# Layout of the split q and k rows: DRAM scratch, its stores and loads, and the per-head selectors of the attention part

A Trainium2 kernel in raw Bass, reviewed for correctness before it was run.

## The reference

~~~python
import numpy as np
import jax
import jax.numpy as jnp
def _softmax(x, axis=-1):
    return jax.nn.softmax(x, axis=axis)
def _gelu(x):
    return jax.nn.gelu(x, approximate=True)
def _silu(x):
    return jax.nn.silu(x)
def _sigmoid(x):
    return jax.nn.sigmoid(x)
def _layernorm(x, axis=-1, eps=1e-05):
    m = jnp.mean(x, axis=axis, keepdims=True)
    v = jnp.var(x, axis=axis, keepdims=True)
    return (x - m) / jnp.sqrt(v + eps)
def _scatter_add(tgt, idx, src, axis=0):
    return tgt.at[idx].add(src)
def _segment_sum(src, seg, n):
    return jax.ops.segment_sum(src, seg, n)
kernel_name = 'mk_vit_tower_d1_tok_img256_r4_ec7b78'
def setup_inputs(seed: int=0):
    np.random.seed(seed)
    _w = jnp.asarray
    def _rec_inputs():
        import jax
        import jax.numpy as jnp
        _rk = jax.random.key(seed)
        x = -0.000392918 + 0.999932 * jax.random.normal(jax.random.fold_in(_rk, 1), (16, 1, 128, 512), jnp.float32)
        return x
    x = _rec_inputs()
    def _L0_tok_setup():
        import jax, jax.numpy as jnp
        import numpy as np
        PATCH = 8
        EMBED = 64
        N_MELS = 128
        N_FRAMES = 512
        BATCH = 64
        NUM_PATCHES = N_MELS // PATCH * (N_FRAMES // PATCH)
        key = jax.random.key(seed)
        k1, k2, k3, k4 = jax.random.split(key, 4)
        x = jax.random.normal(k1, (BATCH, 1, N_MELS, N_FRAMES), dtype=jnp.float32)
        W = jax.random.normal(k2, (EMBED, PATCH * PATCH), dtype=jnp.float32) * (1.0 / np.sqrt(PATCH * PATCH))
        b = jax.random.normal(k3, (EMBED,), dtype=jnp.float32) * 0.01
        pos_embed = jax.random.normal(k4, (1, NUM_PATCHES, EMBED), dtype=jnp.float32) * 0.02
        return {'x': x, 'W': W, 'b': b, 'pos_embed': pos_embed}
    _L0_tok_all = _L0_tok_setup()
    _L0_tok_in = {k: v for k, v in _L0_tok_all.items() if k in ('W', 'b', 'pos_embed')}
    del _L0_tok_all
    def _L0_attn_setup():
        import jax, jax.numpy as jnp
        import numpy as np
        H = 8
        key = jax.random.key(seed)
        ks = jax.random.split(key, 10)
        B, N, D, E = (1, 1024, 64, 16384)
        s = 0.02
        return {'x': jax.random.normal(ks[0], (B, N, D), jnp.float32), 'edge_index': jax.random.randint(ks[1], (2, E), 0, N, jnp.int32), 'edge_attr': jax.random.normal(ks[2], (E, 3), jnp.float32), 'Wq': jax.random.normal(ks[3], (D, D), jnp.float32) * s, 'bq': jnp.zeros((D,), jnp.float32), 'Wk': jax.random.normal(ks[4], (D, D), jnp.float32) * s, 'bk': jnp.zeros((D,), jnp.float32), 'Wv': jax.random.normal(ks[5], (D, D), jnp.float32) * s, 'bv': jnp.zeros((D,), jnp.float32), 'Wo': jax.random.normal(ks[6], (D, D), jnp.float32) * s, 'bo': jnp.zeros((D,), jnp.float32), 'We': jax.random.normal(ks[7], (3, H), jnp.float32) * s, 'be': jnp.zeros((H,), jnp.float32)}
    _L0_attn_all = _L0_attn_setup()
    _L0_attn_in = {k: v for k, v in _L0_attn_all.items() if k in ('edge_index', 'edge_attr', 'Wq', 'bq', 'Wk', 'bk', 'Wv', 'bv', 'Wo', 'bo', 'We', 'be')}
    del _L0_attn_all
    def _L0_ffn_setup():
        import jax, jax.numpy as jnp
        import numpy as np
        NUM_EXPERTS = 8
        TOP_K = 2
        B, S, D = (8, 2048, 64)
        def _moe(tokens, router_w, w1, b1, w2, b2):
            N = tokens.shape[0]
            E = router_w.shape[0]
            logits = tokens.astype(jnp.float32) @ router_w.astype(jnp.float32).T
            probs = jax.nn.softmax(logits, axis=-1)
            rw, re = jax.lax.top_k(probs, TOP_K)
            if TOP_K > 1:
                rw = rw / jnp.maximum(rw.sum(-1, keepdims=True), 1e-12)
            rw = rw.astype(tokens.dtype)
            combine = jnp.zeros((N, E), tokens.dtype).at[jnp.arange(N)[:, None], re].set(rw)
            out = tokens
            for e in range(E):
                h = jax.nn.gelu(tokens @ w1[e] + b1[e], approximate=False)
                y = h @ w2[e] + b2[e]
                out = out + combine[:, e:e + 1] * y
            return out
        key = jax.random.key(seed)
        ks = jax.random.split(key, 4)
        scale = 1.0 / np.sqrt(D).astype(np.float32)
        return {'input_embeddings': jax.random.normal(ks[0], (B, S, D), jnp.float32), 'router_w': jax.random.normal(ks[1], (NUM_EXPERTS, D), jnp.float32) * scale, 'w1': jax.random.normal(ks[2], (NUM_EXPERTS, D, D), jnp.float32) * scale, 'b1': jnp.zeros((NUM_EXPERTS, D), jnp.float32), 'w2': jax.random.normal(ks[3], (NUM_EXPERTS, D, D), jnp.float32) * scale, 'b2': jnp.zeros((NUM_EXPERTS, D), jnp.float32)}
    _L0_ffn_all = _L0_ffn_setup()
    _L0_ffn_in = {k: v for k, v in _L0_ffn_all.items() if k in ('router_w', 'w1', 'b1', 'w2', 'b2')}
    del _L0_ffn_all
    return {'x': x, 'L0_tok_W': _L0_tok_in['W'], 'L0_tok_b': _L0_tok_in['b'], 'L0_tok_pos_embed': _L0_tok_in['pos_embed'], 'L0_attn_edge_index': _L0_attn_in['edge_index'], 'L0_attn_edge_attr': _L0_attn_in['edge_attr'], 'L0_attn_Wq': _L0_attn_in['Wq'], 'L0_attn_bq': _L0_attn_in['bq'], 'L0_attn_Wk': _L0_attn_in['Wk'], 'L0_attn_bk': _L0_attn_in['bk'], 'L0_attn_Wv': _L0_attn_in['Wv'], 'L0_attn_bv': _L0_attn_in['bv'], 'L0_attn_Wo': _L0_attn_in['Wo'], 'L0_attn_bo': _L0_attn_in['bo'], 'L0_attn_We': _L0_attn_in['We'], 'L0_attn_be': _L0_attn_in['be'], 'L0_ffn_router_w': _L0_ffn_in['router_w'], 'L0_ffn_w1': _L0_ffn_in['w1'], 'L0_ffn_b1': _L0_ffn_in['b1'], 'L0_ffn_w2': _L0_ffn_in['w2'], 'L0_ffn_b2': _L0_ffn_in['b2']}
def reference(x, L0_tok_W, L0_tok_b, L0_tok_pos_embed, L0_attn_edge_index, L0_attn_edge_attr, L0_attn_Wq, L0_attn_bq, L0_attn_Wk, L0_attn_bk, L0_attn_Wv, L0_attn_bv, L0_attn_Wo, L0_attn_bo, L0_attn_We, L0_attn_be, L0_ffn_router_w, L0_ffn_w1, L0_ffn_b1, L0_ffn_w2, L0_ffn_b2):
    import jax
    import jax.numpy as jnp
    def _L0_tok_ref(x, W, b, pos_embed):
        import jax, jax.numpy as jnp
        import numpy as np
        PATCH = 8
        EMBED = 64
        N_MELS = 128
        N_FRAMES = 512
        BATCH = 64
        NUM_PATCHES = N_MELS // PATCH * (N_FRAMES // PATCH)
        B = x.shape[0]
        mp, fp = (N_MELS // PATCH, N_FRAMES // PATCH)
        xs = x[:, 0]
        patches = xs.reshape(B, mp, PATCH, fp, PATCH).transpose(0, 1, 3, 2, 4).reshape(B, mp * fp, PATCH * PATCH)
        emb = jnp.einsum('bnk,ek->bne', patches, W) + b
        return emb + pos_embed
    def _L0_attn_ref(x, edge_index, edge_attr, Wq, bq, Wk, bk, Wv, bv, Wo, bo, We, be):
        import jax, jax.numpy as jnp
        import numpy as np
        H = 8
        B, N, D = x.shape
        hd = D // H
        q = (x @ Wq + bq).reshape(B, N, H, hd)
        k = (x @ Wk + bk).reshape(B, N, H, hd)
        v = (x @ Wv + bv).reshape(B, N, H, hd)
        scores = jnp.einsum('bihd,bjhd->bhij', q, k) / jnp.sqrt(jnp.asarray(hd, x.dtype))
        eb = edge_attr @ We + be
        edge_tgt = edge_index[1]
        col_bias = jnp.zeros((H, N), x.dtype).at[:, edge_tgt].set(eb.T)
        scores = scores + col_bias[None, :, None, :]
        attn = jax.nn.softmax(scores, axis=-1)
        out = jnp.einsum('bhij,bjhd->bihd', attn, v).reshape(B, N, D)
        return out @ Wo + bo
    def _L0_ffn_ref(input_embeddings, router_w, w1, b1, w2, b2):
        import jax, jax.numpy as jnp
        import numpy as np
        NUM_EXPERTS = 8
        TOP_K = 2
        B, S, D = (8, 2048, 64)
        def _moe(tokens, router_w, w1, b1, w2, b2):
            N = tokens.shape[0]
            E = router_w.shape[0]
            logits = tokens.astype(jnp.float32) @ router_w.astype(jnp.float32).T
            probs = jax.nn.softmax(logits, axis=-1)
            rw, re = jax.lax.top_k(probs, TOP_K)
            if TOP_K > 1:
                rw = rw / jnp.maximum(rw.sum(-1, keepdims=True), 1e-12)
            rw = rw.astype(tokens.dtype)
            combine = jnp.zeros((N, E), tokens.dtype).at[jnp.arange(N)[:, None], re].set(rw)
            out = tokens
            for e in range(E):
                h = jax.nn.gelu(tokens @ w1[e] + b1[e], approximate=False)
                y = h @ w2[e] + b2[e]
                out = out + combine[:, e:e + 1] * y
            return out
        b, s, d = input_embeddings.shape
        tokens = input_embeddings.reshape(b * s, d)
        return _moe(tokens, router_w, w1, b1, w2, b2).reshape(b, s, d)
    h = _L0_tok_ref(x, L0_tok_W, L0_tok_b, L0_tok_pos_embed)
    h = h + _L0_attn_ref(_layernorm(h, axis=-1), L0_attn_edge_index, L0_attn_edge_attr, L0_attn_Wq, L0_attn_bq, L0_attn_Wk, L0_attn_bk, L0_attn_Wv, L0_attn_bv, L0_attn_Wo, L0_attn_bo, L0_attn_We, L0_attn_be)
    h = h + _L0_ffn_ref(_layernorm(h, axis=-1), L0_ffn_router_w, L0_ffn_w1, L0_ffn_b1, L0_ffn_w2, L0_ffn_b2)
    return h
_drawn_inputs = setup_inputs
def setup_inputs(seed=0):
    import zlib
    import numpy as np
    out = dict(_drawn_inputs(seed))
    spreads = {'L0_attn_bq': (0.0, 0.8),
     'L0_attn_bk': (0.0, 0.8),
     'L0_attn_bv': (0.0, 0.286),
     'L0_attn_bo': (0.0, 0.1),
     'L0_attn_be': (0.0, 0.8),
     'L0_ffn_b1': (0.0, 0.327),
     'L0_ffn_b2': (0.0, 0.1)}
    factors = {'L0_attn_edge_attr': 8.0,
     'L0_attn_Wq': 8.0,
     'L0_attn_Wk': 8.0,
     'L0_attn_Wv': 8.0,
     'L0_attn_We': 8.0}
    for name, (base, spread) in spreads.items():
        noise = np.random.default_rng([zlib.crc32(name.encode()), seed]).standard_normal(out[name].shape)
        drawn = base * np.exp(spread * noise) if base else spread * noise
        out[name] = jnp.asarray(drawn.astype(out[name].dtype))
    for name, factor in factors.items():
        out[name] = (out[name] * factor).astype(out[name].dtype)
    return out
~~~

## The kernel before

This version passed the check below.

Parts that the change does not touch are left out, as marked.

~~~python
import concourse.bass as bass
from concourse import mybir
from contextlib import ExitStack
F32 = mybir.dt.float32
BF16 = mybir.dt.bfloat16
I32 = mybir.dt.int32
ALU = mybir.AluOpType
ACT = mybir.ActivationFunctionType
AX = mybir.AxisListType
P = 128
NB = 16
T = 1024
D = 64
H = 8
HD = D // H
NCH = T // P
E = 16384
EC = E // P
NX = 8
EPS = 1e-5
BANK = 512
PARTS = 3
PART_ROWS = PARTS * PARTS * HD
BIAS_ROW = PART_ROWS
SHIFT_ROW = PART_ROWS + PARTS
SCORE_ROWS = SHIFT_ROW + PARTS
QUADS = 2 * 2 * NCH
BLOCKS = 2 * QUADS
GROUPS = 4
LAG = 2
SCORE_BUFS = 3
PROB_BUFS = 8
EVAC_SLOTS = {8 * g + 7 + LAG: g for g in range(3)}
LAST_EVAC_SLOT = LAG - 1
AUX_SLOTS = {2: ["embed"], 5: ["out_proj"], 9: ["norm_t0"], 10: ["norm_t1"], 11: ["qk0"], 12: ["qk1"],
             13: ["v"], 18: ["sq"], 22: ["post_t0"], 23: ["post_t1"], 24: ["router"], 25: ["flag"],
             30: ["combine_t"]}
PREP = ["embed", "norm_t0", "norm_t1", "qk0", "qk1", "v", "sq", "flag"]
POST = ["out_proj", "post_t0", "post_t1", "router", "combine_t"]
ROUTER_EXP_BLOCK = 53
COMBINE_SLOT = 25
RQ_LIMIT = 31.0
TINY = 1e-30
SECOND = 64
Q_ROWS = SECOND + H
ds = bass.ds
FB_UNITS = 4 * NCH
def steps_of(slot, prep, post):
    return [s for s in AUX_SLOTS.get(slot, []) if (prep and s in PREP) or (post and s in POST)]
def aux_order(prep, post):
    return [s for slot in range(QUADS) for s in steps_of(slot, prep, post)]
def aux_base(b):
    if isinstance(b, int) and b == 0:
        return len(PREP)
    return (len(PREP) + len(POST)) * b + (2 * len(PREP) - len(PREP) - len(POST))
def attention(nc, pool, io, psum, scratch):
    KA, QA, H_all, bmax, ident, ident_bf = (pool[k] for k in ("KA", "QA", "H_all", "bmax", "ident", "ident_bf"))
    parts_d, shift_d, fb_d = scratch["parts"], scratch["shift"], scratch["fb"]
    x2T_d, cT_d = scratch["x2T"], scratch["cT"]
    ctx = ExitStack()
    with ctx:
        def sb(name, shape, dt):
            return ctx.enter_context(nc.sbuf_tensor(name, shape, dt))
        def sem(name):
            return ctx.enter_context(nc.semaphore(name))
        w_tok = sb("w_tok", [D, D], F32)
        w_qk = sb("w_qk", [D, 2 * D], F32)
        w_v = sb("w_v", [D, D], F32)
        w_o = sb("w_o", [P, D], F32)
        w_r = sb("w_r", [D, NX], F32)
        posb = sb("posb", [P, NCH, D], F32)
        tok_b = sb("tok_b", [P, D], F32)
        b_v = sb("b_v", [P, D], F32)
# ... lines 74 to 77 left out
        ones8 = sb("ones8", [H, 1], F32)
        lower = sb("lower", [P, NX, NX], F32)
        neg_half = sb("neg_half", [P, NCH], F32)
        half = sb("half", [H, 1], F32)
# ... lines 82 to 90 left out
        qk_rest = sb("qk_rest", [P, T], F32)
        qk_parts = sb("qk_parts", [P, PARTS, T], BF16)
        squares = sb("squares", [P, T], BF16)
        v_new = sb("v_new", [P, NCH, D], F32)
# ... lines 95 to 102 left out
        excess = sb("excess", [H, 1], F32)
        shift = sb("shift", [Q_ROWS, BANK], F32)
        shift_rest = sb("shift_rest", [Q_ROWS, BANK], F32)
        shift_parts = sb("shift_parts", [Q_ROWS, PARTS, BANK], BF16)
        flags = sb("flags", [1, NB], I32)
        VA = sb("VA", [P, NCH, H, 32], F32)
# ... lines 109 to 111 left out
        def score_buf(i):
            return psum[:, 2 * BANK * i:2 * BANK * (i + 1)]
        def buf_of(k):
            return 1 if k == BLOCKS - 1 else k % SCORE_BUFS
        def last_use(k):
            return max(j for j in range(k - BLOCKS, k) if buf_of(j % BLOCKS) == buf_of(k))
        o_acc = psum[:, 6 * BANK:7 * BANK]
        aux = psum[:, 7 * BANK:8 * BANK]
# ... lines 120 to 137 left out
        flag_ready = sem("flag_ready")
        parts_stored = sem("parts_stored")
        shift_stored = sem("shift_stored")
        aug_loaded = [sem("aug_loaded_0"), sem("aug_loaded_1")]
        va_ready = sem("va_ready")
        scored = sem("scored")
# ... lines 144 to 148 left out
        p_rstd_ready = sem("p_rstd_ready")
        x2_ready = sem("x2_ready")
        x2T_stored = sem("x2T_stored")
        router_exped = sem("router_exped")
        comb_ready = sem("comb_ready")
        cT_stored = sem("cT_stored")
        prep_chain = sem("prep_chain")
        post_chain = sem("post_chain")
        evac_chain = sem("evac_chain")
        fb_scored = sem("fb_scored")
        fb_maxed = sem("fb_maxed")
        fb_chain = sem("fb_chain")
        fb_moved = sem("fb_moved")
        WEIGHTS = 8
        EDGE_CHAIN = 28
        AUG_DMAS = 2 * PARTS * PARTS + 1
        FB_SCORED, FB_MAXED, FB_MOVED, FB_CHAIN = FB_UNITS + 1, FB_UNITS + 1, 32, 4
        PREP_CHAIN, POST_CHAIN, EVAC_CHAIN = 16, 20, 6
        EVAC_BASE = (0, 1, 2, 4, EVAC_CHAIN)
        def later(b):
            return not (isinstance(b, int) and b == 0)
        def alone(eng):
            eng.sem_inc(stood_alone, 1)
        def all_batches(eng, body):
            body(0, True, False)
            with eng.Fori(1, NB - 1) as b:
                body(b, False, False)
            body(NB - 1, False, True)
        def sync_steps(sp):
            def load_x(bp):
                sp.dma_start(xT[:, :], io["xT"][bp, :, :]).then_inc(x_loaded, 16)
            def store_parts(bp):
                sp.wait_ge(parts_ready, bp + 1)
                sp.dma_start(parts_d.rearrange("a r i -> r a i"), qk_parts[:, :, :]).then_inc(parts_stored, 16)
                sp.wait_ge(parts_stored, 16 * (bp + 1))
                alone(sp)
            def store_shift(bp):
                sp.wait_ge(shift_ready, bp + 1)
                for n in range(2):
                    sp.dma_start(shift_d[:, :, n * BANK:(n + 1) * BANK].rearrange("a h i -> h a i"),
                                 shift_parts[n * SECOND:n * SECOND + H, :, :]).then_inc(shift_stored, 16)
                sp.wait_ge(shift_stored, 32 * (bp + 1))
                alone(sp)
            def load_rows(hg):
                rows = slice(32 * hg, 32 * hg + 32)
                krows = slice(D + 32 * hg, D + 32 * hg + 32)
                hs = slice(4 * hg, 4 * hg + 4)
                for a in range(PARTS):
                    r = 24 * a
                    for c in range(PARTS):
                        sp.dma_start(QA[r + 8 * c:r + 8 * c + HD, hs, :],
                                     parts_d[a, rows, :].rearrange("(h d) i -> d h i", d=HD)
                                     ).then_inc(aug_loaded[hg], 16)
                        sp.dma_start(KA[r + 8 * c:r + 8 * c + HD, hs, :],
                                     parts_d[c, krows, :].rearrange("(h d) i -> d h i", d=HD)
                                     ).then_inc(aug_loaded[hg], 16)
            def load_shift(hg):
                hs = slice(4 * hg, 4 * hg + 4)
                sp.dma_start(QA[SHIFT_ROW:SHIFT_ROW + PARTS, hs, :], shift_d[:, hs, :]).then_inc(aug_loaded[hg], 16)
            return load_x, store_parts, store_shift, load_rows, load_shift
        def pool_steps(g):
            def prep_rstd(bp):
                g.wait_ge(var_ready, bp + 1)
                g.tensor_tensor(rstd[:, :], ve[:, :], neg_half[:, :], ALU.pow).then_inc(rstd_ready, 1)
            def prep_rq(bp):
                g.wait_ge(rq2_ready, bp + 1)
                g.tensor_tensor(rq[:, :], rq2[:, :], half[:, :], ALU.pow).then_inc(rq_ready, 1)
            def copy_v(hg):
                hs = slice(4 * hg, 4 * hg + 4)
                src = v_new[:, :, 32 * hg:32 * hg + 32].rearrange("p c (h d) -> p c h d", d=HD)
                g.tensor_copy(VA[:, :, hs, 0:HD], src).then_inc(va_ready, 1)
            return prep_rstd, prep_rq, copy_v
        def vector_steps(v):
            def chain(sem, base, total):
# ... lines 223 to 227 left out
                def close():
                    assert count[0] == total, (count[0], total)
                return link, close
            def layernorm(src, stats_, mv_, ve_, centred_, rstd_, dst, link, ready, rstd_done, count, out_sem):
                for c in range(NCH):
                    last = v.bn_stats(stats_[:, c, :], src(c))
                link(last)
                alone(v)
# ... lines 236 to 238 left out
                v.tensor_scalar(ve_[:, :], mv_[:, :, 1], EPS, None, ALU.add).then_inc(ready, 1)
                link(v.tensor_tensor(centred_[:, :, :], src(None),
                                     mv_[:, :, 0:1].broadcast_to([P, NCH, D]), ALU.subtract))
                v.wait_ge(rstd_done, count)
                return v.tensor_tensor(dst[:, :, :], centred_[:, :, :],
                                       rstd_[:, :].unsqueeze(2).broadcast_to([P, NCH, D]),
                                       ALU.mult).then_inc(out_sem, 1)
            def prep_step(step, bp, filled, st):
                if step == "embed":
                    st["link"], st["close"] = chain(prep_chain, PREP_CHAIN * bp, PREP_CHAIN)
                link, close = st["link"], st["close"]
                v.wait_ge(aux_filled, filled)
                if step == "embed":
                    v.tensor_tensor(H_all[:, ds(bp * NCH, NCH), :], aux.rearrange("p (c e) -> p c e", e=D),
                                    posb[:, :, :], ALU.add).then_inc(aux_drained, 1)
                    v.wait_ge(aux_drained, filled)
                    alone(v)
                    layernorm(lambda c: H_all[:, ds(bp * NCH + c, 1), :] if c is not None
                              else H_all[:, ds(bp * NCH, NCH), :], stats, mv, ve, centred, rstd, xn, link, var_ready, rstd_ready, bp + 1, xn_ready)
                elif step in ("norm_t0", "norm_t1"):
                    n = int(step[-1])
                    v.tensor_copy(xnT[:, n * BANK:(n + 1) * BANK], aux[0:D, :]).then_inc(aux_drained, 1)
                elif step in ("qk0", "qk1"):
                    n = int(step[-1])
                    v.tensor_scalar(qk[:, n * BANK:(n + 1) * BANK], aux, b_qk[:, 0:1], scale_qk[:, 0:1],
                                    ALU.add, ALU.mult).then_inc(aux_drained, 1)
                elif step == "v":
                    if later(bp):
                        v.wait_ge(va_ready, 2 * bp)
                    v.tensor_tensor(v_new[:, :, :], aux.rearrange("p (c e) -> p c e", e=D),
                                    b_v[:, :].unsqueeze(1).broadcast_to([P, NCH, D]),
                                    ALU.add).then_inc(aux_drained, 1)
                    v.wait_ge(aux_drained, filled)
                    if later(bp):
                        v.wait_ge(parts_stored, 16 * bp)
                    link(v.tensor_copy(qk_parts[:, 0, :], qk[:, :]))
                    link(v.tensor_tensor(qk_rest[:, :], qk[:, :], qk_parts[:, 0, :], ALU.subtract))
                    v.tensor_tensor(squares[:, :], qk_parts[:, 0, :], qk_parts[:, 0, :],
                                    ALU.mult).then_inc(squares_ready, 1)
                    link(v.tensor_copy(qk_parts[:, 1, :], qk_rest[:, :]))
                    v.tensor_tensor(qk_parts[:, 2, :], qk_rest[:, :], qk_parts[:, 1, :],
                                    ALU.subtract).then_inc(parts_ready, 1)
                elif step == "sq":
                    v.tensor_copy(sq[:, :], aux)
                    v.reduce_max(sq_max[:, :], aux, AX.X).then_inc(aux_drained, 1)
                    v.wait_ge(aux_drained, filled)
                    alone(v)
                    v.tensor_copy(sq_moved[:, 0:1], sq_max[SECOND:SECOND + H, :])
                    v.tensor_copy(sq_moved[:, 1:2], sq_max[32:32 + H, :])
                    link(v.tensor_copy(sq_moved[:, 2:3], sq_max[32 + SECOND:32 + SECOND + H, :]))
# ... lines 289 to 292 left out
                    link(v.reciprocal(coef[0:H, 1:2], coef[0:H, 0:1]))
                    v.wait_ge(rq_ready, bp + 1)
                    v.tensor_scalar(excess[:, :], rq[:, :], RQ_LIMIT, None, ALU.is_gt
                                    ).then_inc(excess_ready, 1)
# ... lines 297 to 299 left out
                    link(v.tensor_copy(coef[SECOND:SECOND + H, 2:4], coef[0:H, 2:4]))
                    link(v.tensor_scalar(shift[:, :], sq[0:Q_ROWS, :], coef[0:Q_ROWS, 3:4],
                                         coef[0:Q_ROWS, 2:3], ALU.mult, ALU.subtract))
                    if later(bp):
                        v.wait_ge(shift_stored, 32 * bp)
                    link(v.tensor_copy(shift_parts[:, 0, :], shift[:, :]))
                    link(v.tensor_tensor(shift_rest[:, :], shift[:, :], shift_parts[:, 0, :], ALU.subtract))
                    link(v.tensor_copy(shift_parts[:, 1, :], shift_rest[:, :]))
                    close()
                    v.tensor_tensor(shift_parts[:, 2, :], shift_rest[:, :], shift_parts[:, 1, :],
                                    ALU.subtract).then_inc(shift_ready, 1)
                else:
                    v.tensor_scalar(flags[0:1, ds(bp, 1)], aux[0:1, 0:1], 1.0, None,
                                    ALU.min).then_inc(aux_drained, 1)
                    v.wait_ge(aux_drained, filled)
                    v.sem_inc(flag_ready, 1)
            return chain, layernorm, prep_step
        def tensor_steps(pe):
            def aux_step(step, n, done, drained):
# ... lines 319 to 324 left out
                elif step in ("norm_t0", "norm_t1", "post_t0", "post_t1"):
                    src, ready = (xn, xn_ready) if step[0] == "n" else (x2, x2_ready)
                    pe.wait_ge(ready, n + 1)
                    alone(pe)
# ... lines 329 to 366 left out
        with ExitStack() as edge_ctx:
            def esb(name, shape, dt):
                return edge_ctx.enter_context(nc.sbuf_tensor(name, shape, dt))
# ... lines 370 to 398 left out
            b_rest = esb("b_rest", [D, P], F32)
            bparts = esb("bparts", [D, PARTS, P], BF16)
            ones3 = esb("ones3", [PARTS, T], BF16)
            sums = psum[:, 0:EC // 2 * 32]
            biasT_bank = psum[0:D, 5 * BANK:5 * BANK + P]
            top_bank = psum[0:H, 6 * BANK:6 * BANK + P]
            bparts_d = scratch["bparts"]
            tgt_loaded = sem("tgt_loaded")
            edge_w_loaded = sem("edge_w_loaded")
# ... lines 408 to 421 left out
            with nc.Block() as block:
                @block.sync
                def _(sp):
                    load_x, store_parts, store_shift, load_rows, load_shift = sync_steps(sp)
                    sp.dma_start(tgt[:, :], io["tgt"]).then_inc(tgt_loaded, 16)
                    load_x(0)
                    sp.dma_start(w_tok[:, :], io["tok_WT"]).then_inc(w_tok_loaded, 16)
                    sp.dma_start(posb[:, :, :], io["pos"]).then_inc(w_tok_loaded, 16)
                    sp.dma_start(tok_b[:, :], io["tok_b"].partition_broadcast(P)).then_inc(w_tok_loaded, 16)
                    sp.wait_ge(ones_ready, 1)
                    for dst in (QA[BIAS_ROW:BIAS_ROW + PARTS, :, :], KA[SHIFT_ROW:SHIFT_ROW + PARTS, :, :]):
                        sp.dma_start(dst, ones3[:, :].unsqueeze(1).broadcast_to([PARTS, H, T])
                                     ).then_inc(ones_placed, 16)
                    sp.wait_ge(aux_filled, 1)
                    load_x(1)
                    store_parts(0)
                    load_rows(0)
                    load_rows(1)
                    store_shift(0)
                    load_shift(0)
                    load_shift(1)
                    sp.wait_ge(ones_placed, 32)
                @block.scalar
                def _(act):
                    for dst, src in ((w_qk[:, 0:D], io["Wq"]), (w_qk[:, D:2 * D], io["Wk"]),
                                     (b_qk[0:D, :], io["bq"].unsqueeze(1)), (b_qk[D:P, :], io["bk"].unsqueeze(1)),
                                     (w_v[:, :], io["Wv"]), (b_v[:, :], io["bv"].partition_broadcast(P)),
                                     (w_r[:, :], io["router_wT"]), (b_o[:, :], io["bo"].partition_broadcast(P))):
                        act.dma_start(dst, src).then_inc(w_loaded, 16)
                    act.dma_start(we[:, :, :], io["We"].rearrange("c h -> (c h)").partition_broadcast(P)
                                  ).then_inc(edge_w_loaded, 16)
                    act.dma_start(be[:, :], io["be"].partition_broadcast(P)).then_inc(edge_w_loaded, 16)
                    act.wait_ge(const_ready, 1)
                    for h in range(H):
                        r = 32 * (h % 4) + HD * (h // 4)
                        act.dma_start(w_o[r:r + HD, :], io["Wo"][h * HD:(h + 1) * HD, :]).then_inc(w_out_loaded, 16)
                    act.wait_ge(bparts_ready, 1)
                    act.dma_start(bparts_d.rearrange("a h (c p) -> (h c) a p", p=P), bparts[:, :, :]
                                  ).then_inc(bparts_moved, 16)
                    act.wait_ge(bparts_moved, 16)
                    act.dma_start(KA[BIAS_ROW:BIAS_ROW + PARTS, :, :], bparts_d).then_inc(bparts_moved, 16)
                    act.wait_ge(bparts_moved, 32)
                @block.gpsimd
                def _(g):
# ... lines 466 to 472 left out
                    g.wait_ge(iotas, 3)
                    g.memset(ident[:, :], 0.0).then_inc(ident_ready, 1)
                    g.wait_ge(ident_ready, 1)
                    g.affine_select(out=ident[:, :], in_=ident[:, :], compare_op=ALU.not_equal, fill=1.0, base=0,
                                    pattern=[[-1, P]], channel_multiplier=1).then_inc(ident_ready, 1)
                    g.wait_ge(ident_ready, 2)
                    g.tensor_copy(ident_bf[:, :], ident[:, :]).then_inc(ident_ready, 1)
                    g.wait_ge(ident_ready, 3)
                    g.iota(base[:, :], pattern=[[2 * P, EC // 2], [0, 32]], base=0, channel_multiplier=0,
# ... lines 482 to 498 left out
                def _(v):
# ... lines 500 to 545 left out
                    link(last)
                    v.tensor_scalar(valid[:, :], winp[:, :], 0.0, None, ALU.is_gt)
                    link(v.tensor_scalar(first_at[:, :], winp[:, :], -1.0, 0.0, ALU.add, ALU.max))
                    v.tensor_copy(idx[:, :], first_at[:, :]).then_inc(idx_ready, 1)
                    for n, step in enumerate(PREP[1:]):
                        if step == "qk0":
                            v.wait_ge(w_loaded, 16 * WEIGHTS)
                        if step == "sq":
                            break
                        prep_step(step, 0, n + 2, st)
                        if step == "norm_t1":
                            v.memset(VA[:, :, :, :], 0.0).then_inc(va_zeroed, 1)
                            v.wait_ge(va_zeroed, 1)
                            v.memset(VA[:, :, :, HD:HD + 1], 1.0).then_inc(const_ready, 1)
                            v.wait_ge(ident_ready, 3)
                            v.tensor_reduce(lower[:, 0, :], ident[:, 0:D].rearrange("p (h d) -> p h d", d=HD),
                                            AX.X, ALU.add)
                            link(v.tensor_reduce(lower[:, 1, :], ident[:, D:P].rearrange("p (h d) -> p h d", d=HD),
                                                 AX.X, ALU.add))
                            link(v.tensor_copy(sel_sq[:, :, 0:H], lower[:, 0:2, :]))
                            link(v.memset(lower[:, :, :], 0.0))
                            for e in range(1, NX):
                                v.memset(lower[:, e, 0:e], 1.0)
                            v.memset(oT_norm[:, :, :, :], 0.0).then_inc(const_ready, 1)
                    v.wait_ge(edge_w_loaded, 32)
                    v.wait_ge(gathered, 16 * NCH)
                    for c in range(3):
                        dst = bias if c == 0 else term
                        link(v.tensor_tensor(dst[:, :, :], attr[:, :, c:c + 1].broadcast_to([P, NCH, H]),
                                             we[:, c, :].unsqueeze(1).broadcast_to([P, NCH, H]), ALU.mult))
                        if c:
                            link(v.tensor_tensor(bias[:, :, :], bias[:, :, :], term[:, :, :], ALU.add))
                    link(v.tensor_tensor(bias[:, :, :], bias[:, :, :],
# ... lines 579 to 583 left out
                    link(v.tensor_copy(biasT[:, :], biasT_bank))
                    link(v.tensor_copy(bparts[:, 0, :], biasT[:, :]))
                    link(v.tensor_tensor(b_rest[:, :], biasT[:, :], bparts[:, 0, :], ALU.subtract))
                    link(v.tensor_copy(bparts[:, 1, :], b_rest[:, :]))
                    v.tensor_tensor(bparts[:, 2, :], b_rest[:, :], bparts[:, 1, :],
                                    ALU.subtract).then_inc(bparts_ready, 1)
                    link(v.reduce_max(bmax[:, :], top_bank, AX.X))
# ... lines 591 to 594 left out
                def _(pe):
# ... lines 596 to 599 left out
                    for m in range(EC):
                        for g in range(2):
                            tile = 32 * (2 * (m % 2) + g)
                            rows = slice(64 * g, 64 * g + 64)
                            last = pe.matmul(sums[tile:tile + 32, 32 * (m // 2):32 * (m // 2) + 32],
                                             hot_a[rows, m, :], hot_b[rows, m, :], start=True, stop=True)
                        if m % 32 == 31:
                            last.then_inc(edges_summed, 1)
                    pe.wait_ge(ident_ready, 3)
                    for i, step in enumerate(PREP):
                        if step == "qk0":
                            pe.wait_ge(w_loaded, 16 * WEIGHTS)
                        if step == "sq":
                            pe.wait_ge(const_ready, 5)
                            pe.wait_ge(bias_ready, 1)
                            pe.transpose(biasT_bank, bias_hj[:, :, :].rearrange("p h c -> p (h c)"), ident[:, :])
                            pe.transpose(top_bank, bias_top[:, :], ident[:, :]).then_inc(bias_turned, 1)
                        if i:
                            aux_step(step, 0, i + 1, i)
                    pe.wait_ge(w_out_loaded, 16 * H)
        probs = sb("probs", [P, PROB_BUFS, 2 * BANK], F32)
        ON = sb("ON", [P, T], F32)
# ... lines 622 to 649 left out
        with nc.Block() as block:
            @block.sync
            def _(sp):
                load_x, store_parts, store_shift, load_rows, load_shift = sync_steps(sp)
                def body(b, first, last, next_x=True):
                    order = aux_order(not last, not first)
                    if not last:
                        for hg in range(2):
                            sp.wait_ge(aug_loaded[hg], 16 * AUG_DMAS * (b + 1))
                            alone(sp)
                        if next_x:
# ... lines 661 to 690 left out
            def _(g):
                prep_rstd, prep_rq, copy_v = pool_steps(g)
                def post_pow(bq):
                    g.wait_ge(p_var_ready, bq + 1)
                    g.tensor_tensor(p_rstd[:, :], p_ve[:, :], neg_half[:, :], ALU.pow).then_inc(p_rstd_ready, 1)
                def body(b, first, last):
# ... lines 697 to 710 left out
            def _(act):
# ... lines 712 to 722 left out
                def fallback(b, hg, flag):
                    with act.If(flag != 0):
                        act.wait_ge(fb_maxed, FB_MAXED * (2 * b + hg + 1))
                        act.dma_start(fb_d.rearrange("a u p -> u a p"), fb_parts[:, :, :]).then_inc(fb_moved, 16)
                        act.wait_ge(fb_moved, FB_MOVED * (2 * b + hg) + 16)
                        act.dma_start(QA[SHIFT_ROW:SHIFT_ROW + PARTS, 4 * hg:4 * hg + 4, :],
                                      fb_d.rearrange("a (h c) p -> a h (c p)", h=4)).then_inc(fb_moved, 16)
                    with act.Else():
                        act.sem_inc(fb_moved, FB_MOVED)
# ... lines 732 to 743 left out
            def _(v):
                chain, layernorm, prep_step = vector_steps(v)
                def post_step(step, bq, filled, st):
                    if step == "out_proj":
                        st["plink"], st["pclose"] = chain(post_chain, POST_CHAIN * bq, POST_CHAIN)
# ... lines 749 to 751 left out
                    if step == "out_proj":
# ... lines 753 to 757 left out
                        layernorm(lambda c: h1[:, c, :] if c is not None else h1[:, :, :], p_stats, p_mv, p_ve,
                                  p_centred, p_rstd, x2, link, p_var_ready, p_rstd_ready, bq + 1, x2_ready)
                        v.wait_ge(x2_ready, bq + 1)
                        v.tensor_tensor(hq, h1[:, :, :], x2[:, :, :], ALU.add)
                    elif step in ("post_t0", "post_t1"):
                        n = int(step[-1])
                        if n == 0 and later(bq):
                            v.wait_ge(x2T_stored, 16 * bq)
                        v.tensor_copy(x2T[:, n * BANK:(n + 1) * BANK], aux[0:D, :]).then_inc(aux_drained, 1)
                    elif step == "router":
# ... lines 768 to 771 left out
                    else:
                        if later(bq):
                            v.wait_ge(cT_stored, 16 * bq)
                        v.tensor_copy(cT[:, :], aux[0:PARTS * NX, :].bitcast(BF16)).then_inc(aux_drained, 1)
                def combine(bq, st):
                    link, close = st["plink"], st["pclose"]
                    v.wait_ge(router_exped, bq + 1)
                    link(v.tensor_reduce(r_sum[:, :], router_e[:, :, :], AX.X, ALU.add))
                    link(v.reciprocal(r_inv[:, :], r_sum[:, :]))
# ... lines 781 to 878 left out
            def _(pe):
# ... lines 880 to 907 left out
                def fallback(b, hg, flag):
                    base = 2 * b + hg
                    with pe.If(flag != 0):
# ... lines 911 to 922 left out
                        pe.transpose(psum[0:FB_UNITS, 4 * BANK:4 * BANK + P], fb_max[:, :],
                                     ident[:, :]).then_inc(fb_scored, 1)
                    with pe.Else():
                        pe.sem_inc(fb_scored, FB_SCORED)
                    pe.wait_ge(fb_moved, FB_MOVED * (base + 1))
                def body(b, first, last):
# ... lines 929 to 931 left out
                    for q in range(QUADS):
                        if q % 16 == 0:
                            pe.wait_ge(aug_loaded[q // 16], 16 * AUG_DMAS * (b + 1))
                            fallback(b, q // 16, flag)
                        scores(b, q)
# ... lines 937 to 949 left out
def experts(nc, pool, io, psum, scratch, out):
    H_all, ident = pool["H_all"], pool["ident"]
    ctx = ExitStack()
    with ctx:
        def sb(name, shape, dt):
            return ctx.enter_context(nc.sbuf_tensor(name, shape, dt))
        def sem(name):
            return ctx.enter_context(nc.semaphore(name))
        PAIRS = NX // 2
        UNITS = 2 * PAIRS
        KC = PARTS * NX
# ... lines 961 to 992 left out
        LOADS = 3 + PARTS
        BODY = 2 * UNITS
        with nc.Block() as block:
# ... lines 996 to 1047 left out
            def _(v):
                v.memset(w1[D:P, :], 0.0)
                v.memset(x2T[D:P, :, :], 0.0)
                v.tensor_tensor(fold[:, :], ident[:, 0:D], ident[:, D:P], ALU.add).then_inc(zeroed, 1)
                v.wait_ge(loaded, 16 * LOADS)
                for n, ins in enumerate((
# ... lines 1054 to 1064 left out
                def take(pair, half, first):
# ... lines 1066 to 1070 left out
                    v.tensor_tensor(result[:, s, 4 * hh:4 * hh + 4, :], ybank[half % 2].rearrange(
                        "p (c e) -> p c e", e=D), rows, ALU.add).then_inc(y_taken, 1)
                def body(pair, first):
                    for i in range(BODY):
# ... lines 1075 to 1091 left out
            def _(pe):
# ... lines 1093 to 1118 left out
                def body(pair, first):
                    for i in range(BODY):
                        half, m = i // PAIRS, i % PAIRS
                        s, cols = half // 2, slice((half % 2) * BANK, (half % 2 + 1) * BANK)
                        if i % UNITS == 0:
                            pe.wait_ge(tokens[s], 32 * pair + 32)
# ... lines 1125 to 1132 left out
                        if i % 2 and (i >= 3 or not first):
                            sum_two(pair, i - 3, first)
                        if m == 2 and (half >= 1 or not first):
                            by_token(pair, half - 1, first)
                body(0, True)
                with pe.Fori(1, NB // 2) as pair:
                    body(pair, False)
                sum_two(NB // 2 - 1, BODY - 2, False)
                by_token(NB // 2 - 1, 3, False)
def vit_tower(nc, xT, tok_WT, tok_b, pos, tgt, edge_attr, Wq, bq, Wk, bk, Wv, bv, Wo, bo, We, be, router_wT,
              w1, b1, w2, b2, out):
    io = dict(xT=xT, tok_WT=tok_WT, tok_b=tok_b, pos=pos, tgt=tgt, edge_attr=edge_attr, Wq=Wq, bq=bq, Wk=Wk, bk=bk,
              Wv=Wv, bv=bv, Wo=Wo, bo=bo, We=We, be=be, router_wT=router_wT, w1=w1, b1=b1, w2=w2, b2=b2)
    def dram(name, shape, dt):
        return nc.dram_tensor(name, shape, dt, kind="Internal").ap()
    scratch = dict(bparts=dram("bparts_d", [PARTS, H, T], BF16), parts=dram("parts_d", [PARTS, P, T], BF16),
                   shift=dram("shift_d", [PARTS, H, T], BF16), fb=dram("fb_d", [PARTS, FB_UNITS, P], BF16),
                   x2T=dram("x2T_d", [NB, D, T], F32), cT=dram("cT_d", [NB, PARTS * NX, T], BF16))
    with ExitStack() as ctx:
        def sb(name, shape, dt):
            return ctx.enter_context(nc.sbuf_tensor(name, shape, dt))
        psum = ctx.enter_context(nc.psum_tensor("psum", [P, 8 * BANK], F32))
        pool = dict(H_all=sb("H_all", [P, NB * NCH, D], F32), ident=sb("ident", [P, P], F32),
                    ident_bf=sb("ident_bf", [P, P], BF16), bmax=sb("bmax", [H, 1], F32))
        with ExitStack() as ctx2:
            pool["KA"] = ctx2.enter_context(nc.sbuf_tensor("KA", [P, H, T], BF16))
            pool["QA"] = ctx2.enter_context(nc.sbuf_tensor("QA", [P, H, T], BF16))
            attention(nc, pool, io, psum, scratch)
        experts(nc, pool, io, psum, scratch, out)
def kernel(x, L0_tok_W, L0_tok_b, L0_tok_pos_embed, L0_attn_edge_index, L0_attn_edge_attr, L0_attn_Wq, L0_attn_bq,
           L0_attn_Wk, L0_attn_bk, L0_attn_Wv, L0_attn_bv, L0_attn_Wo, L0_attn_bo, L0_attn_We, L0_attn_be,
           L0_ffn_router_w, L0_ffn_w1, L0_ffn_b1, L0_ffn_w2, L0_ffn_b2):
    import numpy as np
    import concourse.bacc as bacc
    from concourse.bass_utils import run_bass_kernel_spmd
    def laid(a):
        return np.ascontiguousarray(a)
    x = np.asarray(x)
    side = HD
    mp, fp = x.shape[2] // side, x.shape[3] // side
    patches = x[:, 0].reshape(NB, mp, side, fp, side).transpose(0, 2, 4, 1, 3).reshape(NB, D, T)
    w1 = np.asarray(L0_ffn_w1)
    arrays = dict(
        xT=laid(patches), tok_WT=laid(np.asarray(L0_tok_W).T), tok_b=laid(L0_tok_b),
        pos=laid(np.asarray(L0_tok_pos_embed).reshape(NCH, P, D).transpose(1, 0, 2)),
        tgt=laid(np.asarray(L0_attn_edge_index)[1].reshape(EC, P).T), edge_attr=laid(L0_attn_edge_attr),
        Wq=laid(L0_attn_Wq), bq=laid(L0_attn_bq), Wk=laid(L0_attn_Wk), bk=laid(L0_attn_bk),
        Wv=laid(L0_attn_Wv), bv=laid(L0_attn_bv), Wo=laid(L0_attn_Wo), bo=laid(L0_attn_bo),
        We=laid(L0_attn_We), be=laid(L0_attn_be), router_wT=laid(np.asarray(L0_ffn_router_w).T),
        w1=laid(w1.transpose(1, 0, 2).reshape(D, NX * D)),
        b1=laid(np.asarray(L0_ffn_b1).reshape(NX // 2, P).T),
        w2=laid(np.asarray(L0_ffn_w2).reshape(NX // 2, P, D).transpose(1, 0, 2)), b2=laid(L0_ffn_b2))
    nc = bacc.Bacc("TRN2", target_bir_lowering=False, num_devices=1)
    args = {n: nc.dram_tensor(f"in_{n}", a.shape, mybir.dt.from_np(a.dtype), kind="ExternalInput").ap()
            for n, a in arrays.items()}
    out = nc.dram_tensor("out_h", (NB, T, D), F32, kind="ExternalOutput").ap()
    vit_tower(nc, **args, out=out)
    r = run_bass_kernel_spmd(nc, [{f"in_{n}": a for n, a in arrays.items()}], core_ids=[0])
    return r.results[0]["out_h"]
~~~

## The change

The loads that build the augmented score operands QA and KA are cut from eighteen per head group to six, each filling 24 partitions. The columns of Wq, Wk, bq and bk are permuted on the host so that a group of four heads lies dim by dim, which makes four head rows of one dim adjacent in DRAM. The k parts are stored as k0, k1, k2, k0, k1, so three windows of three, set against a fixed q0, q1, q2, give all nine part products. Semaphore counts, the head selectors for the squared norms and the order of the first loads follow the new layout.

~~~diff
--- before.py
+++ after.py
@@ -54,9 +54,9 @@
         return len(PREP)
     return (len(PREP) + len(POST)) * b + (2 * len(PREP) - len(PREP) - len(POST))
 def attention(nc, pool, io, psum, scratch):
     KA, QA, H_all, bmax, ident, ident_bf = (pool[k] for k in ("KA", "QA", "H_all", "bmax", "ident", "ident_bf"))
-    parts_d, shift_d, fb_d = scratch["parts"], scratch["shift"], scratch["fb"]
+    q_parts_d, k_parts_d, shift_d, fb_d = (scratch[k] for k in ("q_parts", "k_parts", "shift", "fb"))
     x2T_d, cT_d = scratch["x2T"], scratch["cT"]
     ctx = ExitStack()
     with ctx:
         def sb(name, shape, dt):
@@ -160,9 +160,10 @@
         fb_chain = sem("fb_chain")
         fb_moved = sem("fb_moved")
         WEIGHTS = 8
         EDGE_CHAIN = 28
-        AUG_DMAS = 2 * PARTS * PARTS + 1
+        AUG_DMAS = 2 * PARTS + 1
+        PARTS_STORES = 16 * 6
         FB_SCORED, FB_MAXED, FB_MOVED, FB_CHAIN = FB_UNITS + 1, FB_UNITS + 1, 32, 4
         PREP_CHAIN, POST_CHAIN, EVAC_CHAIN = 16, 20, 6
         EVAC_BASE = (0, 1, 2, 4, EVAC_CHAIN)
         def later(b):
@@ -178,10 +179,16 @@
             def load_x(bp):
                 sp.dma_start(xT[:, :], io["xT"][bp, :, :]).then_inc(x_loaded, 16)
             def store_parts(bp):
                 sp.wait_ge(parts_ready, bp + 1)
-                sp.dma_start(parts_d.rearrange("a r i -> r a i"), qk_parts[:, :, :]).then_inc(parts_stored, 16)
-                sp.wait_ge(parts_stored, 16 * (bp + 1))
+                for hg in range(2):
+                    for w, dst in enumerate((q_parts_d, k_parts_d)):
+                        rows = slice(w * D + hg * 32, w * D + hg * 32 + 32)
+                        sp.dma_start(dst[hg, 0:PARTS].rearrange("a r i -> r a i"), qk_parts[rows, :, :]
+                                     ).then_inc(parts_stored, 16)
+                    sp.dma_start(k_parts_d[hg, PARTS:2 * PARTS - 1].rearrange("a r i -> r a i"),
+                                 qk_parts[rows, 0:PARTS - 1, :]).then_inc(parts_stored, 16)
+                sp.wait_ge(parts_stored, PARTS_STORES * (bp + 1))
                 alone(sp)
             def store_shift(bp):
                 sp.wait_ge(shift_ready, bp + 1)
                 for n in range(2):
@@ -189,19 +196,13 @@
                                  shift_parts[n * SECOND:n * SECOND + H, :, :]).then_inc(shift_stored, 16)
                 sp.wait_ge(shift_stored, 32 * (bp + 1))
                 alone(sp)
             def load_rows(hg):
-                rows = slice(32 * hg, 32 * hg + 32)
-                krows = slice(D + 32 * hg, D + 32 * hg + 32)
                 hs = slice(4 * hg, 4 * hg + 4)
-                for a in range(PARTS):
-                    r = 24 * a
-                    for c in range(PARTS):
-                        sp.dma_start(QA[r + 8 * c:r + 8 * c + HD, hs, :],
-                                     parts_d[a, rows, :].rearrange("(h d) i -> d h i", d=HD)
-                                     ).then_inc(aug_loaded[hg], 16)
-                        sp.dma_start(KA[r + 8 * c:r + 8 * c + HD, hs, :],
-                                     parts_d[c, krows, :].rearrange("(h d) i -> d h i", d=HD)
+                for turn in range(PARTS):
+                    r = slice(PARTS * HD * turn, PARTS * HD * (turn + 1))
+                    for dst, src in ((QA, q_parts_d[hg, 0:PARTS]), (KA, k_parts_d[hg, turn:turn + PARTS])):
+                        sp.dma_start(dst[r, hs, :], src.rearrange("a (d h) i -> (a d) h i", h=4)
                                      ).then_inc(aug_loaded[hg], 16)
             def load_shift(hg):
                 hs = slice(4 * hg, 4 * hg + 4)
                 sp.dma_start(QA[SHIFT_ROW:SHIFT_ROW + PARTS, hs, :], shift_d[:, hs, :]).then_inc(aug_loaded[hg], 16)
@@ -269,9 +270,9 @@
                                     b_v[:, :].unsqueeze(1).broadcast_to([P, NCH, D]),
                                     ALU.add).then_inc(aux_drained, 1)
                     v.wait_ge(aux_drained, filled)
                     if later(bp):
-                        v.wait_ge(parts_stored, 16 * bp)
+                        v.wait_ge(parts_stored, PARTS_STORES * bp)
                     link(v.tensor_copy(qk_parts[:, 0, :], qk[:, :]))
                     link(v.tensor_tensor(qk_rest[:, :], qk[:, :], qk_parts[:, 0, :], ALU.subtract))
                     v.tensor_tensor(squares[:, :], qk_parts[:, 0, :], qk_parts[:, 0, :],
                                     ALU.mult).then_inc(squares_ready, 1)
@@ -435,11 +436,11 @@
                     sp.wait_ge(aux_filled, 1)
                     load_x(1)
                     store_parts(0)
                     load_rows(0)
-                    load_rows(1)
                     store_shift(0)
                     load_shift(0)
+                    load_rows(1)
                     load_shift(1)
                     sp.wait_ge(ones_placed, 32)
                 @block.scalar
                 def _(act):
@@ -557,11 +558,13 @@
                             v.memset(VA[:, :, :, :], 0.0).then_inc(va_zeroed, 1)
                             v.wait_ge(va_zeroed, 1)
                             v.memset(VA[:, :, :, HD:HD + 1], 1.0).then_inc(const_ready, 1)
                             v.wait_ge(ident_ready, 3)
-                            v.tensor_reduce(lower[:, 0, :], ident[:, 0:D].rearrange("p (h d) -> p h d", d=HD),
+                            v.tensor_reduce(lower[:, 0, :].rearrange("p (g h) -> p g h", g=2),
+                                            ident[:, 0:D].rearrange("p (g d h) -> p g h d", g=2, h=4),
                                             AX.X, ALU.add)
-                            link(v.tensor_reduce(lower[:, 1, :], ident[:, D:P].rearrange("p (h d) -> p h d", d=HD),
+                            link(v.tensor_reduce(lower[:, 1, :].rearrange("p (g h) -> p g h", g=2),
+                                            ident[:, D:P].rearrange("p (g d h) -> p g h d", g=2, h=4),
                                                  AX.X, ALU.add))
                             link(v.tensor_copy(sel_sq[:, :, 0:H], lower[:, 0:2, :]))
                             link(v.memset(lower[:, :, :], 0.0))
                             for e in range(1, NX):
@@ -1144,9 +1147,10 @@
     io = dict(xT=xT, tok_WT=tok_WT, tok_b=tok_b, pos=pos, tgt=tgt, edge_attr=edge_attr, Wq=Wq, bq=bq, Wk=Wk, bk=bk,
               Wv=Wv, bv=bv, Wo=Wo, bo=bo, We=We, be=be, router_wT=router_wT, w1=w1, b1=b1, w2=w2, b2=b2)
     def dram(name, shape, dt):
         return nc.dram_tensor(name, shape, dt, kind="Internal").ap()
-    scratch = dict(bparts=dram("bparts_d", [PARTS, H, T], BF16), parts=dram("parts_d", [PARTS, P, T], BF16),
+    scratch = dict(bparts=dram("bparts_d", [PARTS, H, T], BF16), q_parts=dram("q_parts_d", [2, PARTS, 32, T], BF16),
+                   k_parts=dram("k_parts_d", [2, 2 * PARTS - 1, 32, T], BF16),
                    shift=dram("shift_d", [PARTS, H, T], BF16), fb=dram("fb_d", [PARTS, FB_UNITS, P], BF16),
                    x2T=dram("x2T_d", [NB, D, T], F32), cT=dram("cT_d", [NB, PARTS * NX, T], BF16))
     with ExitStack() as ctx:
         def sb(name, shape, dt):
@@ -1166,8 +1170,11 @@
     import concourse.bacc as bacc
     from concourse.bass_utils import run_bass_kernel_spmd
     def laid(a):
         return np.ascontiguousarray(a)
+    def by_dim(w):
+        w = np.asarray(w)
+        return laid(w.reshape(w.shape[:-1] + (2, 4, HD)).swapaxes(-1, -2).reshape(w.shape))
     x = np.asarray(x)
     side = HD
     mp, fp = x.shape[2] // side, x.shape[3] // side
     patches = x[:, 0].reshape(NB, mp, side, fp, side).transpose(0, 2, 4, 1, 3).reshape(NB, D, T)
@@ -1175,9 +1182,9 @@
     arrays = dict(
         xT=laid(patches), tok_WT=laid(np.asarray(L0_tok_W).T), tok_b=laid(L0_tok_b),
         pos=laid(np.asarray(L0_tok_pos_embed).reshape(NCH, P, D).transpose(1, 0, 2)),
         tgt=laid(np.asarray(L0_attn_edge_index)[1].reshape(EC, P).T), edge_attr=laid(L0_attn_edge_attr),
-        Wq=laid(L0_attn_Wq), bq=laid(L0_attn_bq), Wk=laid(L0_attn_Wk), bk=laid(L0_attn_bk),
+        Wq=by_dim(L0_attn_Wq), bq=by_dim(L0_attn_bq), Wk=by_dim(L0_attn_Wk), bk=by_dim(L0_attn_bk),
         Wv=laid(L0_attn_Wv), bv=laid(L0_attn_bv), Wo=laid(L0_attn_Wo), bo=laid(L0_attn_bo),
         We=laid(L0_attn_We), be=laid(L0_attn_be), router_wT=laid(np.asarray(L0_ffn_router_w).T),
         w1=laid(w1.transpose(1, 0, 2).reshape(D, NX * D)),
         b1=laid(np.asarray(L0_ffn_b1).reshape(NX // 2, P).T),
~~~

## The check

The check is the build for the chip, then a run in the instruction-level simulator with its race detector on. The run must end, and the outputs must be finite and agree with the reference within bounds. The ways it can end:

A. it passes
B. a data race: two accesses to the same memory (SBUF, PSUM or DRAM) that nothing orders, a PSUM bank conflict among them
C. a semaphore race: a wait that different increments can meet, or an increment or clear that is not ordered with a wait and can change what the wait sees
D. deadlock or hang: instructions wait on each other for ever, whether the build finds the cycle, the simulator stops, or the run times out
E. NaN or inf turns up in an output or on the way
F. wrong values: finite, but they differ from the reference by more than the check allows
G. a read of memory that was never written or still holds another tile's data, or an access out of bounds
H. the build refuses the kernel: no space, an operand or instruction that the hardware rules do not allow, or a check of the builder such as low-precision accumulation
I. the chip stops the program with an error

## The review, before the run

**Row layout.** `by_dim` reshapes 64 columns to (2, 4, 8) and swaps the last two axes. Row g·32 + d·4 + h then holds head 4g+h, dim d. Weights and biases get the same permutation, including the 1-D biases, where `w.shape[:-1]` is empty. The row order of `xnT` is untouched. V and Wo are not permuted and need not be, since q and k meet only in scores.

**Nine products.** Turn t fills rows 24t to 24t+23. QA gets parts 0, 1, 2 there, and KA gets `k_parts_d[hg, turn:turn + PARTS]`, which is part (t+a) mod 3. Over t and a this covers every (q part, k part) pair once, with dim d at offset 8a+d on both sides. Only the order of the sum over 72 rows differs from before. `BIAS_ROW` and `SHIFT_ROW` stay put.

**Views.** In `"a (d h) i -> (a d) h i"` with h=4, d has step 4T and count 8, and a has step 32T. They merge into 24 rows of step 4T. The target `QA[r, hs, :]` is 24 by 4 by T, so the shapes agree. Partition starts 0, 24 and 48 belong to DMAs, not engine operands. Indexing 4-D scratch with two indices is new in the visible text. It relies on ordinary partial indexing, a small build risk.

**Scratch coverage.** After the inner loop `rows` still names the k rows (w=1), so the extra store of `qk_parts[rows, 0:PARTS - 1, :]` writes k0, k1 into slots 3 and 4. All five slots are written. Stores into slots 0:3 and 3:5 are disjoint, as are the two hg blocks.

**parts_stored.** Three stores per hg, times two, times 16, gives 96 = `PARTS_STORES`. SP waits for 96·(bp+1) before any load. Vector waits for 96·bp before rewriting `qk_parts`. Both are full totals, so no subset of the six DMAs can satisfy a wait early.

**aug_loaded.** Six row loads plus one shift load make 7 = `AUG_DMAS`, or 112 per batch on each semaphore. The SP and PE waits both use the constant. The last value, 1792, is below the old 4864.

**Scratch reuse.** At the top of body b, SP waits `aug_loaded[hg]` for both groups before the next stores. Loads of batch b from `q_parts_d` and `k_parts_d` have therefore finished before batch b+1 overwrites them. The SP body that guards QA and KA against PE reads is not touched. The new loads write the same rows and head slices through the same `load_rows(hg)` call.

**First batch order.** `load_rows(1)` moves behind `store_shift(0)` and `load_shift(0)`. `store_shift` waits on `shift_ready`, which Vector reaches without any QA or KA load. The move therefore creates no cycle. Loads still in flight at the end of the block write QA and KA, which outlive the edge tensors, and body 0 waits for them.

**Selectors.** `sel_sq` must follow the row order. The reduce now views ident as `"p (g d h) -> p g h d"` and sums over d into (g, h). For column g·32+d·4+h this yields head 4g+h, matching `by_dim`. Input is 128×2×4×8 and output 128×2×4; three free dims are also used in the VA copy. The number of linked instructions is unchanged, so `EDGE_CHAIN` holds.

**Other layout users.** `b_qk` arrives permuted. `scale_qk` is not in view; it must be constant over the q rows and over the k rows, as the 1/√hd scaling suggests. `squares` works row by row. Shift and bias are per head, the flag per batch. The fallback's PE part is not shown. It would matter only if it read a subset of the 72 product rows, since their pair order has changed.

**Least trust.** The fallback matmuls and the SP body that are not shown, for an assumption about the old row order or a literal count.

A 0.89, B 0.02, C 0.01, D 0.01, E 0.005, F 0.03, G 0.01, H 0.02, I 0.005.

Forecast: A.

## The result

The version passed the check.

## Why

The pass rests on five places; a sixth, the selectors, is hardly tested by the values.

**Pairing of parts.** The q side always loads `q_parts_d[hg, 0:PARTS]`; the k side loads `k_parts_d[hg, turn:turn + PARTS]` from slots k0, k1, k2, k0, k1. Turn 0 pairs (0,0), (1,1), (2,2). Turn 1 pairs (0,1), (1,2), (2,0). Turn 2 pairs (0,2), (1,0), (2,1). Each of the nine products appears once, with dim d at offset 8a+d on both sides. Rows 0 to 71 are filled as before, so `BIAS_ROW` and `SHIFT_ROW` keep their places.

**The two extra slots.** They come from `qk_parts[rows, 0:PARTS - 1, :]`, where `rows` is left over from the inner loop and holds the last tuple entry, the k rows. Were `rows` the q rows at that store, slots 3 and 4 would hold q0 and q1 and spoil pairs (2,0), (1,0) and (2,1) (not run).

**The row permutation.** `by_dim` puts head 4g+h, dim d at row 32g+4d+h for Wq, Wk and both biases. That gives the DRAM view `"a (d h) i -> (a d) h i"` steps of 32T for a and 4T for d with eight d, so the two merge into one dimension of 24 rows. In the old order, d would step T and h 8T, and a and d could not merge. Permuting the weights without the biases would add the wrong bias to most rows (not run).

**Counts.** Three stores for each of two groups at 16 make 96, which is `PARTS_STORES`; both the SP wait and the Vector wait use it. Six row loads and one shift load make 7, which is `AUG_DMAS`. The printed waits on `aug_loaded` use that name. Vector's old `16 * bp`, left unchanged, would have been a real slip: at the next batch it would wait only for 16 of the 96, so it would no longer state that all six stores had finished (not run).

**Reuse of scratch.** In every batch but the last, the SP body opens with a wait for the full `16 * AUG_DMAS * (b + 1)` on both groups, so the loads of batch b have read both scratch tensors before the next stores overwrite them. Within a batch, `sp.wait_ge(parts_stored, PARTS_STORES * (bp + 1))` stands between the stores and the loads. In the first batch `load_rows(1)` now follows `store_shift(0)`. That function waits for `shift_ready`, which Vector raises at the end of its `sq` step after waits on the tensor engine and GpSimd; no printed wait on that path needs the loads of QA or KA, so no cycle arises.

**Selectors.** The reduce over `"p (g d h) -> p g h d"` follows `by_dim`. The values alone say little here. In the printed lines the squared norms feed only the shift and the flag, and the shift rows in QA meet ones in KA. A shift is thus the same for all keys of one query, and cancels when the sum from the ones column of `VA` divides the output, as long as the exponentials stay in range. A wrong selector might have passed; the index algebra is the proof.

The evidence does not settle whether the fallback branch was taken on these inputs, what `scale_qk` holds row by row, or how much time the change saves. No run leaves out a part, so the weight of each line is reasoned, not measured.

## On a chip

By the DMA: Bandwidth & Descriptors page of the Trainium skill, a load with 24 rows outermost on both sides runs on 12 engines and adds 4 of its 16 to the semaphore without waiting for any data; the printed waits on `aug_loaded` ask for full totals, so this should do no harm on a chip. No chip run is shown, so the cost or gain of six larger loads against eighteen small ones stays open.

## The review in hindsight

The forecast was right. The deciding steps were writing out the (t+a) mod 3 pairing, noticing that "`rows` still names the k rows (w=1)", and recounting both semaphores to 96 and 112 per batch against every printed wait.

The selectors were checked by index, which is the right way. One thing went unsaid: in the printed lines the squared norms set only a shift that cancels in the softmax, and the flag, so an error there could have left the outputs within bounds. The value check is weak in that place.

The caution about lines left out was fair. `AUG_DMAS` and `load_rows` are shared by name, and the printed waits on those counts use the name.

## What to carry to other kernels

When rows of an operand are permuted, follow the permutation through every user: weights, biases, selectors and both sides of each product. Write the pairs out. When the number of DMAs behind a semaphore changes, recount each producer and change every wait with it, the ones on other engines included. Values that cancel later, such as a softmax shift while the exponentials stay in range, are hardly tested by the output, so prove them from the indices.
